# A change to a kernel

A Trainium2 kernel in raw Bass. Each change is traced through the code before it is run; then its result is given, and at the end why.

## The inputs

From the reference program:

~~~python
kernel_name = 'mk_flamingo_gated_d2_seqx_r4_fb84e5'
~~~

The reference program's inputs, by name, type and shape:

~~~text
x: float32 [16, 100, 512]
ctx_512: float32 [16, 361, 128]
g_xattn: float32 [2]
g_ffn: float32 [2]
L0_xattn_Wq: float32 [2048, 512]
L0_xattn_w_kc_q: float32 [16, 128, 384]
L0_xattn_w_kc_kv: float32 [16, 128, 128]
L0_xattn_W_qr: float32 [16, 384, 64]
L0_xattn_W_kr: float32 [16, 128, 64]
L0_xattn_Wo: float32 [512, 2048]
L0_ffn_w_gate: float32 [2048, 512]
L0_ffn_w_up: float32 [2048, 512]
L0_ffn_w_down: float32 [512, 2048]
L1_xattn_Wq: float32 [512, 512]
L1_xattn_Wkv_expand: float32 [1024, 128]
L1_xattn_Wout: float32 [512, 512]
L1_ffn_Wr: float32 [512, 7]
L1_ffn_br: float32 [7]
L1_ffn_gate_bias: float32 [7]
L1_ffn_Wup: float32 [7, 512, 512]
L1_ffn_bup: float32 [7, 512]
L1_ffn_Wgate: float32 [7, 512, 512]
L1_ffn_bgate: float32 [7, 512]
L1_ffn_Wdown: float32 [7, 512, 512]
L1_ffn_bdown: float32 [7, 512]
L1_ffn_Wsu: float32 [512, 512]
L1_ffn_bsu: float32 [512]
L1_ffn_Wsg: float32 [512, 512]
L1_ffn_bsg: float32 [512]
L1_ffn_Wsd: float32 [512, 512]
L1_ffn_bsd: float32 [512]
~~~

## The kernel

This version passes the check below. Parts that the changes do not touch are left out, as marked.

~~~python
from contextlib import ExitStack
import concourse.bass as bass
from concourse import mybir
from concourse.alu_op_type import AluOpType as ALU
F32 = mybir.dt.float32
F32R = mybir.dt.float32r
BF16 = mybir.dt.bfloat16
I32 = mybir.dt.int32
ACT = mybir.ActivationFunctionType
AX = mybir.AxisListType
B, S, D = 16, 100, 512
L, DC = 361, 128
LE = L + L % 2
KC = D // 128
EPS = 1e-5
H0, DK, CQ, R = 16, 128, 384, 64
PAIRS = H0 // 2
CB = CQ // 128
# ... lines 19 to 21 left out
NT = 400
# ... lines 23 to 32 left out
        self.ident = self.sbuf("identity", [128, 128])
# ... lines 34 to 41 left out
        self.ps = ctx.enter_context(nc.psum_tensor("banks", [128, 8, 512], F32))
    def sbuf(self, name, shape, dt=F32, ctx=None):
        return (ctx or self.ctx).enter_context(self.nc.sbuf_tensor(name, shape, dt))
    def sem(self, name):
        s = self.nc.alloc_semaphore(name)
        self.stage_sems.append(s)
        return s
# ... lines 49 to 86 left out
    nc, ps = core.nc, core.ps
# ... lines 88 to 91 left out
        def sb(name, shape, dt=F32):
            return core.sbuf(tag + name, shape, dt, own)
        def sem(name):
            return core.sem(tag + name)
# ... lines 96 to 106 left out
        rank = sb("q_rank", [2 * R, NT])
# ... lines 108 to 123 left out
        turn, kept, kv_roped = sem("turn"), sem("kept"), sem("kv_roped")
# ... lines 125 to 241 left out
        b_psum, b_done = sem("qbig_psum"), sem("qbig_roped")
# ... lines 243 to 358 left out
                def turn_probs(n, j):
                    pe.wait_ge(s_norm, n * ITEMS + j + 1)
                    if j >= 1:
                        pe.wait_ge(t_out, n * ITEMS + j)
                    for c in range(LCN):
                        mm = pe.transpose(ps[0:LC, T_BANK, c * S:(c + 1) * S],
                                          prob[:, j % 4, c * LC:(c + 1) * LC], core.ident[0:S, 0:S])
                    mm.then_inc(t_psum, 1)
# ... lines 367 to 441 left out
                def high(n, u):
                    act.wait_ge(a_psum, n * UNITS + u + 1)
                    if u >= 2:
                        act.wait_ge(b_psum, (n * UNITS + u - 1) * CB)
                    act.copy(qh[:, u % 2, :], ps[:, u % 2, 0:NT]).then_inc(a_high, 1)
# ... lines 447 to 507 left out
                def low(n, u):
                    dve.wait_ge(a_high, n * UNITS + u + 1)
                    dve.tensor_tensor(ql[:, u % 2, :], ps[:, u % 2, 0:NT], qh[:, u % 2, :].bitcast(F32),
                                      ALU.subtract).then_inc(a_low, 1)
# ... lines 512 to 593 left out
def quantised_ffn(core, w_ffn):
    nc, ps = core.nc, core.ps
    tag = "qf_"
    GATE, UP, DOWN = range(3)
    with ExitStack() as own:
        def sb(name, shape, dt=F32):
            return core.sbuf(tag + name, shape, dt, own)
        def sem(name):
            return core.sem(tag + name)
# ... lines 603 to 631 left out
        with nc.Block() as block:
# ... lines 633 to 654 left out
            def _(act):
# ... lines 656 to 667 left out
                def x_round(g):
                    act.wait_ge(n_small, 2 * g + 2)
                    for k in range(XG):
                        t = g * XG + k
                        act.activation(xn[g % 2][:, k, :], xn[g % 2][:, k, :], ACT.Identity,
                                       bias=rnd[0:S, 0:1], scale=xinv[:, t:t + 1]).then_inc(n_mul, 1)
# ... lines 674 to 776 left out
        with nc.Block() as block:
            @block.tensor
            def _(pe):
# ... lines 780 to 789 left out
                def turn(t, par, first=False):
                    pe.wait_ge(h_q, t + 1)
                    for half in range(2):
                        if not first:
                            pe.wait_ge(t_out, t * 2 + half - 1)
                        for k in range(IC // 2):
                            i = half * (IC // 2) + k
                            mm = pe.transpose(pst(half)[:, k, :], hq[:, par, i * 128:(i + 1) * 128],
                                              identb[0:S, 0:S])
                        mm.then_inc(t_psum, 1)
# ... lines 800 to 818 left out
            def _(act):
                def own_scale(t, par):
                    act.copy(gs[:, par:par + 1], gscale[:, bass.ds(t, 1)]).then_inc(gs_ready, 1)
                def widen(t, par, c):
                    act.wait_ge(gs_ready, t + 1)
                    act.wait_ge(g_psum, t * NC + c + 1)
                    act.activation(h[:, par, c * 512:(c + 1) * 512], ps[0:S, c % 2, :], ACT.Silu,
                                   scale=gs[:, par:par + 1]).then_inc(g_out, 1)
                def turn(t, par):
                    for half in range(2):
                        act.wait_ge(t_psum, t * 2 + half + 1)
                        act.copy(hqt[:, par, half * (IC // 2):(half + 1) * (IC // 2), :], pst(half)).then_inc(t_out, 1)
# ... lines 831 to 872 left out
                def add(t, par):
                    dve.wait_ge(o_psum, t + 1)
                    x = core.x[:, bass.ds(t, 1), :].rearrange("p t d -> p (t d)")
                    dve.scalar_tensor_tensor(out=x, in0=ps[0:S, 6 + par, :], scalar=oscale[:, par:par + 1],
                                             in1=x, op0=ALU.mult, op1=ALU.add).then_inc(o_add, 1)
# ... lines 878 to 890 left out
HD = D // H1
# ... lines 892 to 895 left out
def causal_attention(core, ctx_in, w_att):
    nc, ps = core.nc, core.ps
    tag = "ca_"
    with ExitStack() as own:
        def sb(name, shape, dt=F32):
            return core.sbuf(tag + name, shape, dt, own)
        def sem(name):
            return core.sem(tag + name)
# ... lines 904 to 960 left out
        with nc.Block() as block:
            @block.tensor
            def _(pe):
# ... lines 964 to 975 left out
                def turn(g, j):
                    pe.wait_ge(s_norm, g * ITEMS + j + 1)
                    if j >= 2:
                        pe.wait_ge(t_out, g * ITEMS + j - 1)
                    for h in range(HPB):
                        mm = pe.transpose(ps[0:S, 2 + j % 2, h * S:(h + 1) * S], p[:, j % 4, h, :],
                                          core.ident[0:S, 0:S])
                    mm.then_inc(t_psum, 1)
# ... lines 984 to 1056 left out
            def _(act):
# ... lines 1058 to 1067 left out
                def queries(g, c):
                    act.wait_ge(q_psum, g * KC + c + 1)
                    act.activation(qt[:, c].rearrange("p b s -> p (b s)"), ps[:, 4 + c % 2, 0:NT], ACT.Copy,
                                   scale=float(HD) ** -0.5).then_inc(q_out, 1)
                with act.Fori(0, B // GB) as g:
# ... lines 1073 to 1086 left out
                    for s in range(SLOTS):
# ... lines 1088 to 1095 left out
                        if s < ITEMS:
                            act.wait_ge(s_max, g * ITEMS + s + 1)
                            for h in range(HPB):
                                act.activation(p[:, s % 4, h, :], p[:, s % 4, h, :], ACT.Exp,
                                               bias=mx[:, s % 4, h:h + 1]).then_inc(s_exp, 1)
# ... lines 1101 to 1116 left out
            def _(dve):
                with dve.Fori(0, B // GB) as g:
                    for t in range(GB):
# ... lines 1120 to 1127 left out
                        if t >= 1:
                            dve.wait_ge(x_high, g * GB + t)
                            dve.tensor_tensor(xtl[:, :, (t - 1) * S:t * S],
                                              ps[:, 2 + (t - 1) % 2, 0:KC * S].rearrange("p (k s) -> p k s", k=KC),
                                              xth[:, :, (t - 1) * S:t * S].bitcast(F32), ALU.subtract).then_inc(x_low, 1)
                    dve.wait_ge(x_high, g * GB + GB)
                    dve.tensor_tensor(xtl[:, :, (GB - 1) * S:],
                                      ps[:, 2 + (GB - 1) % 2, 0:KC * S].rearrange("p (k s) -> p k s", k=KC),
                                      xth[:, :, (GB - 1) * S:].bitcast(F32), ALU.subtract).then_inc(x_low, 1)
                    for s in range(SLOTS):
# ... lines 1138 to 1157 left out
                        if s >= PV_AT and (s - PV_AT) % KC == 0:
                            b = (s - PV_AT) // KC
                            dve.wait_ge(m_high, g * GB + b + 1)
                            dve.scalar_tensor_tensor(out=ol[:, b % 2].rearrange("p c s -> p (c s)"),
                                                     in0=ps[:, 5, 0:KC * S], scalar=core.gates[:, 1:2],
                                                     in1=oh[:, b % 2].rearrange("p c s -> p (c s)").bitcast(F32),
                                                     op0=ALU.mult, op1=ALU.subtract).then_inc(m_low, 1)
# ... lines 1165 to 1169 left out
E = 7
EA = E + 1
MATS = 3
UP, GATE, DOWN = range(MATS)
BT = 128
BN = 2 * BT
N_TOK = B * S
ROWS = N_TOK + BT
SH_TILES = -(-N_TOK // BT)
SH = -(-SH_TILES // 2)
RB = E + (2 * N_TOK - E) // BN
# ... lines 1181 to 1186 stand in the diff
    return 2 * j if j < SH else SH_TILES + 2 * (j - SH)
def version_of(j):
    return max(0, j - SH + 1)
def first_block(v):
    return v + SH - 1 if v else 0
def expert_ffn(core, w_exp, b_exp, b_down, w_router, b_router, order, tokens, out):
    nc, ps = core.nc, core.ps
# ... lines 1194 to 1196 left out
    with ExitStack() as own:
        def sb(name, shape, dt=F32):
            return core.sbuf(tag + name, shape, dt, own)
        def sem(name):
            return core.sem(tag + name)
        raw = sb("raw_weights", [128, MATS, KC * D])
        wh, wl = sb("weights_high", [128, MATS, KC * D], F32R), sb("weights_low", [128, MATS, KC * D], F32R)
        xn = sb("xn", [S, 4, D])
        xth, xtl = sb("xn_t_high", [128, 2, KC, S], F32R), sb("xn_t_low", [128, 2, KC, S], F32R)
        xg = sb("block_rows", [128, 2, 2, D])
        xbh, xbl = sb("block_t_high", [128, 2, KC, BN], F32R), sb("block_t_low", [128, 2, KC, BN], F32R)
        uh, ul = sb("u_high", [128, KC, BN], F32R), sb("u_low", [128, KC, BN], F32R)
        gh, gl = sb("g_high", [128, KC, BN], F32R), sb("g_low", [128, KC, BN], F32R)
        sg, gm = sb("silu_gate", [128, 2, BN]), sb("g", [128, KC, BN])
# ... lines 1211 to 1219 stand in the diff
        seq = sb("order", [128, E + RB])
        logit, biased = sb("logits", [S, B, E]), sb("biased", [S, B, E])
        one, two, hit = sb("first", [S, B, E]), sb("second", [S, B, E]), sb("hit", [S, B, E])
        both, earlier = sb("chosen", [S, B, E]), sb("earlier_in_tile", [S, B, E])
        top = sb("top", [S, B])
        before, ones = sb("before", [S, S]), sb("ones", [S, 128])
# ... lines 1226 to 1232 left out
        entry = sb("entry", [S, B, 2, 2], I32)
        tab = sb("slots", [128, RT, 2], I32)
        ns = NormSems(core, tag)
# ... lines 1236 to 1241 stand in the diff
        rows_pad, out_pad, tab_pad = sem("rows_pad"), sem("out_pad"), sem("table_pad")
        step_done, d_exp, r_exp = sem("router_step"), sem("less_max"), sem("router_exp")
        chosen, ranked, moved = sem("chosen"), sem("ranked"), sem("rank_moved")
        pg_done, pg_t, pg_out, b_psum, b_add = sem("probs"), sem("probs_turned"), sem("probs_t_out"), sem("bias_psum"), sem("bias_added")
        out_init, entries, filed, tab_in = sem("out_init"), sem("entries"), sem("table_filed"), sem("table_in")
# ... lines 1247 to 1249 left out
        t_psum, xb_high, xb_low = sem("block_turned"), sem("block_high"), sem("block_low")
        u_psum, u_high, u_low = sem("u_psum"), sem("u_high"), sem("u_low")
        g_psum, g_silu, g_mul, g_high, g_low = sem("g_psum"), sem("g_silu"), sem("g_mul"), sem("g_high"), sem("g_low")
        d_psum = sem("down_psum")
        y_act, y_dve = sem("y_first"), sem("y_second")
# ... lines 1255 to 1262 stand in the diff
            return ps[:, 2:4, :].rearrange("p b (k n) -> p (b k) n", k=2)[:, :, 0:n]
        def mat(w, m):
            return w[:, m, :].rearrange("p (k d) -> p k d", k=KC)
        def bias_of(j, m, c):
            v = version_of(j)
            return bsel[:, v, m * KC + c:m * KC + c + 1]
        def scale_of(tile):
            if tile < SH_TILES:
                return core.gates[:, 3:4]
            return tab[:, tile - SH_TILES, 1:2].bitcast(F32)
        def rows_in(j):
            if j < SH:
                return xg_in[j % 2], 16 * (j // 2 + 1)
            return xr_in[j % 2], 32 * len(range(SH + (SH + j) % 2, j + 1, 2))
        def slot_uses(tile):
            return 16 * (tile // YS + 1)
        def y_wait(eng, tile):
            if tile >= YS:
                eng.wait_ge(y_added[tile % YS], slot_uses(tile - YS))
        def second_tiles(j):
# ... lines 1283 to 1289 stand in the diff
                def load(e, m):
                    sp.dma_start(raw[:, m, :], w_exp[e, m]).then_inc(w_in[m], 16)
                def rows_of(j):
                    n = tiles_of(j)
                    last = min(B - 1, (BN * j + BT * n - 1) // S)
                    for k in range(4):
                        sp.wait_ge(rows_out[k], 16 * len(range(k, last + 1, 4)))
                    if BN * j + BT * n > N_TOK:
                        sp.wait_ge(rows_pad, 16)
                    if j >= 2:
                        sp.wait_ge(t_psum, j - 1)
# ... lines 1301 to 1311 stand in the diff
                sp.dma_start(rows[N_TOK:ROWS, :], zero[:]).then_inc(rows_pad, 16)
                sp.dma_start(out[N_TOK:ROWS, :], zero[:]).then_inc(out_pad, 16)
                sp.dma_start(table.rearrange("(p j) c -> p (j c)", p=BT), tab[:].rearrange("p j c -> p (j c)")).then_inc(tab_pad, 16)
                for t in range(B):
                    sp.wait_ge(normed, t + 1)
                    sp.dma_start(rows[t * S:(t + 1) * S, :], xn[:, t % 4, :]).then_inc(rows_out[t % 4], 16)
                    if t == 5:
                        rows_of(0)
# ... lines 1320 to 1323 left out
                for g in range(4):
                    sp.wait_ge(b_add, 4 * g + 4)
                    sp.dma_start(out[4 * g * S:(4 * g + 4) * S, :].rearrange("(t s) d -> s t d", t=4),
                                 core.x[:, 4 * g:4 * g + 4, :]).then_inc(out_init, 16)
                rows_of(4)
                sp.wait_ge(owners, 2)
                for v in range(1, RB + 1):
                    e = sp.value_load(owner_i[0:1, v - 1:v], min_val=0, max_val=E - 1)
                    for m in range(MATS):
                        sp.wait_ge(w_low[m], v)
                        sp.dma_start(raw[:, m, :], w_exp[bass.ds(e, 1), m].rearrange("e p d -> p (e d)")).then_inc(w_in[m], 16)
                    if v == 1:
                        rows_of(5)
                        sp.wait_ge(filed, 16 * 2 * B)
                        sp.dma_start(tab[:].rearrange("p j c -> p (j c)"), table.rearrange("(p j) c -> p (j c)", p=BT)).then_inc(tab_in, 16)
                        rows_of(6)
            @block.scalar
            def _(act):
                def high(v, m):
                    j = first_block(v)
                    act.wait_ge(w_in[m], (v + 1) * 16)
                    if v and m == UP:
                        act.wait_ge(u_psum, j * KC)
                    elif v and m == GATE:
                        act.wait_ge(g_psum, j * KC)
                    elif v:
                        act.wait_ge(d_psum, first_tile(j))
                    act.copy(wh[:, m, :], raw[:, m, :]).then_inc(w_high[m], 1)
                def row_norm(t):
# ... lines 1353 to 1355 left out
                    act.activation(xn[:, t % 4, :], core.x[:, t, :], ACT.Identity, bias=core.nmr[:, t:t + 1],
                                   scale=core.rstd[:, t:t + 1]).then_inc(normed, 1)
                def block_high(j):
                    act.wait_ge(t_psum, j + 1)
                    act.copy(xbh[:, j % 2, :, 0:width(j)], turnb(width(j))).then_inc(xb_high, 1)
                def up_high(j):
                    n = width(j)
# ... lines 1363 to 1371 stand in the diff
                            if j * KC + c >= 2:
                                act.wait_ge(g_mul, j * KC + c - 1)
                            act.activation(sg[:, c % 2, 0:n], gateb(c, n), ACT.Silu, bias=bias_of(j, GATE, c)).then_inc(g_silu, 1)
# ... lines 1375 to 1380 stand in the diff
                    y_wait(act, tile)
                    act.activation(y[:, tile % YS, :], ps[:, 6, :], ACT.Copy, scale=scale_of(tile)).then_inc(y_act, 1)
                norm_stats_act(act, core, ns, range(B))
                act.wait_ge(ns.rstd, 6)
                row_norm(0)
                row_norm(1)
                for t in range(B):
# ... lines 1388 to 1391 left out
                        act.wait_ge(x_free, t - 1)
                    act.copy(xth[:, t % 2], ps[:, t % 2, 0:KC * S].rearrange("p (k s) -> p k s", k=KC)).then_inc(x_high, 1)
# ... lines 1394 to 1423 stand in the diff
                def step(ins):
                    done[0] += 1
                    ins.then_inc(step_done, 1)
                    dve.wait_ge(step_done, done[0])
                def low(v, m):
                    dve.wait_ge(w_high[m], v + 1)
                    dve.tensor_tensor(wl[:, m, :], raw[:, m, :], wh[:, m, :].bitcast(F32),
                                      ALU.subtract).then_inc(w_low[m], 1)
                def block_low(j):
                    n = width(j)
                    dve.wait_ge(xb_high, j + 1)
                    dve.tensor_tensor(xbl[:, j % 2, :, 0:n], turnb(n), xbh[:, j % 2, :, 0:n].bitcast(F32),
                                      ALU.subtract).then_inc(xb_low, 1)
                def up_low(j):
# ... lines 1438 to 1454 stand in the diff
                    y_wait(dve, tile)
                    dve.tensor_scalar(y[:, tile % YS, :], ps[:, 7, :], scale_of(tile), None, ALU.mult).then_inc(y_dve, 1)
                wide = [S, B, E]
                tops = top[:].unsqueeze(2).to_broadcast(wide)
                def choose():
                    dve.wait_ge(x_free, B)
                    seqs = seq[0:S, 0:E].unsqueeze(1).to_broadcast(wide)
                    step(dve.tensor_tensor(logit[:], ps[0:S, 4, 0:B * EA].rearrange("p (t e) -> p t e", t=B)[:, :, 0:E],
# ... lines 1463 to 1477 left out
                    dve.tensor_tensor(hit[:], logit[:], tops, ALU.subtract).then_inc(d_exp, 1)
                def weigh():
                    dve.wait_ge(r_exp, 1)
                    step(dve.tensor_reduce(top[:], hit[:], AX.X, ALU.add))
                    step(dve.reciprocal(top[:], top[:]))
                    step(dve.tensor_scalar(top[:], top[:], core.gates[0:S, 3:4], None, ALU.mult))
# ... lines 1484 to 1489 stand in the diff
                def place():
                    dve.wait_ge(moved, 2)
# ... lines 1492 to 1494 left out
                    step(dve.tensor_scalar(blocks[:], upto[:, :, B - 1], BN / 2 - 0.75, 1.0 / BN, ALU.add, ALU.mult))
# ... lines 1496 to 1513 left out
                    for k, which in enumerate((one, two)):
                        step(dve.tensor_tensor(hit[:], which[:], pg[:, :, 0:E], ALU.mult))
                        dve.tensor_reduce(entry[:, :, k, 1].bitcast(F32), hit[:], AX.X, ALU.add).then_inc(entries, 1)
# ... lines 1517 to 1528 left out
                def choose_biases():
                    blocks_e = [128, RB, E]
                    for k in range(2 * KC):
                        step(dve.tensor_tensor(past[:], mine[:], bias[:, 0:E, k].unsqueeze(1).to_broadcast(blocks_e), ALU.mult))
                        ins = dve.tensor_reduce(bsel[:, 1:RB + 1, k], past[:], AX.X, ALU.add)
                        if k == 2 * KC - 1:
                            ins.then_inc(bias_ready, 1)
# ... lines 1536 to 1542 stand in the diff
                dve.tensor_tensor(wrl[:], wr[:], wrh[:].bitcast(F32), ALU.subtract).then_inc(r_split, 1)
                dve.tensor_copy(bsel[:, 0, :], bias[:, E, :]).then_inc(bias_ready, 1)
                for t in range(B):
                    dve.wait_ge(x_high, t + 1)
                    dve.tensor_tensor(xtl[:, t % 2], ps[:, t % 2, 0:KC * S].rearrange("p (k s) -> p k s", k=KC),
# ... lines 1548 to 1579 stand in the diff
                    if j == 3:
# ... lines 1581 to 1594 stand in the diff
                pool.affine_select(out=before[:], in_=before[:], compare_op=ALU.is_gt, fill=0.0, base=0,
                                   pattern=[[1, S]], channel_multiplier=-1).then_inc(consts, 1)
# ... lines 1597 to 1599 left out
                def gather(j):
                    pool.wait_ge(t_psum, j - 1)
                    for i in range(2):
                        at = first_tile(j) + i - SH_TILES
                        pool.indirect_dma_start(out=xg[:, j % 2, i, :], out_offset=None, in_=rows,
                                                in_offset=bass.IndirectOffsetOnAxis(ap=tab[:, at, 0:1], axis=0)
                                                ).then_inc(xr_in[j % 2], 16)
                def add(tile):
                    if tile < SH_TILES:
                        pool.wait_ge(*((y_dve, tile // 2 + 1) if tile % 2 else (y_act, tile // 2 + 1)))
                        pool.dma_start(out[tile * BT:(tile + 1) * BT, :], y[:, tile % YS, :],
                                       accum_op=ALU.add).then_inc(y_added[tile % YS], 16)
                        return
                    j = SH + (tile - SH_TILES) // 2
                    if (tile - SH_TILES) % 2:
                        pool.wait_ge(y_dve, second_tiles(j))
                    else:
                        pool.wait_ge(y_act, j + 1)
                    pool.wait_ge(y_added[(tile - 1) % YS], slot_uses(tile - 1))
                    pool.indirect_dma_start(out=out, out_offset=bass.IndirectOffsetOnAxis(ap=tab[:, tile - SH_TILES, 0:1], axis=0),
                                            in_=y[:, tile % YS, :], in_offset=None,
                                            compute_op=ALU.add).then_inc(y_added[tile % YS], 16)
                def file(k):
                    t, c = k // 2, k % 2
                    pool.indirect_dma_start(out=table, out_offset=bass.IndirectOffsetOnAxis(ap=row[:, t, c:c + 1], axis=0),
# ... lines 1625 to 1634 stand in the diff
                    if j == ADD_FROM:
# ... lines 1636 to 1648 stand in the diff
                                           gh[:, c, 0:width(j)].bitcast(F32), ALU.subtract).then_inc(g_low, 1)
                        if j in FILE_AT:
                            n = 2 * B // len(FILE_AT) // KC
                            for k in range(n):
                                file((FILE_AT.index(j) * KC + c) * n + k)
                for tile in range(added, TILES):
                    add(tile)
                for k in range(TILES - YS, TILES):
                    pool.wait_ge(y_added[k % YS], slot_uses(k))
            @block.tensor
            def _(pe):
                passes = ((0, 0), (0, 1), (1, 0))
                def turn(j):
                    pe.wait_ge(*rows_in(j))
                    if j:
# ... lines 1664 to 1669 stand in the diff
                                              xg[:, j % 2, i, k * 128:(k + 1) * 128], core.ident[:])
                    mm.then_inc(t_psum, 1)
                def up(j):
                    n, v = width(j), version_of(j)
                    pe.wait_ge(xb_low, j + 1)
                    pe.wait_ge(w_low[UP], v + 1)
# ... lines 1676 to 1697 stand in the diff
                            for i, (a, x) in enumerate(passes):
                                mm = pe.matmul(gateb(c, n), mat((wh, wl)[a], GATE)[:, k, c * 128:(c + 1) * 128],
# ... lines 1700 to 1720 stand in the diff
                        for i, (a, m) in enumerate(((xth, wrh), (xth, wrl), (xtl, wrh))):
                            mm = pe.matmul(ps[0:S, 4, t * EA:(t + 1) * EA], a[:, t % 2, k, :], m[:, k, :],
                                           start=(k == 0 and i == 0), stop=(k == KC - 1 and i == 2))
                    mm.then_inc(x_free, 1)
                def rank():
                    pe.wait_ge(consts, 5)
                    pe.wait_ge(chosen, 1)
                    flat = both[:].rearrange("p b e -> p (b e)")
                    pe.matmul(ps[0:S, 6, 0:B * E], before[:], flat, start=True, stop=True)
                    pe.matmul(ps[:, 6, B * E:2 * B * E], ones[:], flat, start=True, stop=True).then_inc(ranked, 1)
                pe.wait_ge(r_split, 2)
                for t in range(B + 1):
                    if t < B:
# ... lines 1734 to 1736 left out
                        for k in range(KC):
                            mm = pe.transpose(ps[:, t % 2, k * S:(k + 1) * S], xn[:, t % 4, k * 128:(k + 1) * 128],
                                              core.ident[0:S, 0:S])
                        mm.then_inc(x_t, 1)
# ... lines 1741 to 1775 stand in the diff
    with ExitStack() as ctx:
        core = Core(nc, ctx)
        for half in range(2):
            latent_attention(core, half, x, ctx_512, g_xattn, g_ffn, w_pack, rope_q, rope_k, half == 0)
# ... lines 1780 to 1790 left out
def layouts(np, inputs):
# ... lines 1792 to 1795 left out
    wr = a["L0_xattn_W_qr"]
    wr = np.stack([wr, np.roll(wr, -(CQ // 2), axis=1)], 0)
    wr = wr.reshape(2, PAIRS, 2, CB, 128, R).transpose(1, 4, 0, 3, 2, 5).reshape(PAIRS, 128, -1)
# ... lines 1799 to 1812 left out
    gate, up, down = (a["L0_ffn_w_" + k].T for k in ("gate", "up", "down"))
# ... lines 1814 to 1823 left out
    bias = np.stack([np.concatenate([a["L1_ffn_" + n], a["L1_ffn_" + m][None]], 0)
# ... lines 1825 to 1827 left out
    wr = np.zeros((D, EA), np.float32)
# ... lines 1829 to 1846 left out
~~~

## The check

Each version is built for the chip and then run in the instruction-level simulator with its race detector on. The run must end, and the outputs must be finite and agree with the reference within bounds. A version can fail by a data race, a semaphore race, a deadlock, NaN or inf, wrong values, a read of memory that it has not written, or a refusal by the build. The simulator fills memory that was never written with NaN and refuses most reads of bytes that still belong to an earlier tile.

## Change 1, to the kernel above

~~~diff
--- before.py
+++ after.py
@@ -1181,6 +1181,7 @@
 RT = 2 * RB
 BLOCKS = SH + RB
 YS = 8
+PGW = 64 + EA
 def tiles_of(j):
     return SH_TILES - 2 * (SH - 1) if j == SH - 1 else 2
 def first_tile(j):
@@ -1211,9 +1212,10 @@
         y = sb("block_out", [128, YS, D])
         zero = sb("zero_rows", [128, D])
         bias, bsel = sb("biases", [128, EA, 2 * KC]), sb("block_biases", [128, RB + 1, 2 * KC])
-        bd = sb("bias_down", [EA, D])
+        bd, bdr = sb("bias_down", [PGW, D]), sb("bias_down_parts", [PGW, D], F32R)
         pg = sb("gated_probs", [S, B, EA])
-        pgt = sb("gated_probs_t", [EA, B, S])
+        pgr = sb("gated_probs_parts", [S, B, PGW], F32R)
+        pgt = sb("gated_probs_t", [PGW, B, S], F32R)
         wr = sb("router", [128, KC, EA])
         wrh, wrl = sb("router_high", [128, KC, EA], F32R), sb("router_low", [128, KC, EA], F32R)
         br = sb("router_bias", [S, 2, E])
@@ -1236,6 +1238,7 @@
         w_in = [sem(f"weights_in{m}") for m in range(MATS)]
         w_high, w_low = [sem(f"weights_high{m}") for m in range(MATS)], [sem(f"weights_low{m}") for m in range(MATS)]
         small_in, consts, tri_one = sem("small_in"), sem("consts"), sem("before_one")
+        bias_zero, bias_split, pg_zero, pg_split = sem("bias_zero"), sem("bias_split"), sem("probs_zero"), sem("probs_split")
         r_split = sem("router_split")
         normed, x_t, x_high, x_low, x_free = sem("normed"), sem("x_transposed"), sem("x_high"), sem("x_low"), sem("x_routed")
         rows_out = [sem(f"rows_out{k}") for k in range(4)]
@@ -1255,8 +1258,8 @@
         y_added = [sem(f"y_added{k}") for k in range(YS)]
         def width(j):
             return BT * tiles_of(j)
-        def upb(c, n):
-            return ps[:, c % 2, c // 2 * BN:c // 2 * BN + n]
+        def upb(j, c, n):
+            return ps[:, 6 * (j % 2) + c % 2, c // 2 * BN:c // 2 * BN + n]
         def gateb(c, n):
             return ps[:, 4 + c % 2, c // 2 * BN:c // 2 * BN + n]
         def turnb(n):
@@ -1283,7 +1286,7 @@
             return sum(tiles_of(i) - 1 for i in range(j + 1))
         BIAS_AT = (1, 2)
         FILE_AT = (1, 2, 3, 4)
-        ADD_FROM = 3
+        ADD_FROM = 4
         with nc.Block() as block:
             @block.sync
             def _(sp):
@@ -1301,11 +1304,14 @@
                     sp.dma_start(xg[:, j % 2, 0:n, :],
                                  rows[BN * j:BN * j + BT * n, :].rearrange("(i p) d -> p i d", i=n)
                                  ).then_inc(xg_in[j % 2], 16)
-                for dst, src in ((wr[:], w_router), (bias[:], b_exp), (bd[:], b_down),
+                for dst, src in ((wr[:], w_router), (bias[:], b_exp),
                                  (br[:].rearrange("p a e -> p (a e)"), b_router.rearrange("(o a) e -> o (a e)", o=1).to_broadcast([S, 2 * E])),
                                  (seq[:], order.rearrange("(o e) -> o e", o=1).to_broadcast([128, E + RB])),
                                  (entry[:], tokens)):
                     sp.dma_start(dst, src).then_inc(small_in, 16)
+                sp.wait_ge(bias_zero, 1)
+                for k in range(3):
+                    sp.dma_start(bd[32 * k:32 * k + EA, :], b_down).then_inc(small_in, 16)
                 for m in range(MATS):
                     load(E, m)
                 sp.wait_ge(consts, 2)
@@ -1363,9 +1369,9 @@
                     act.wait_ge(bias_ready, 1 if j < SH else 2)
                     for c in range(KC):
                         act.wait_ge(u_psum, j * KC + c + 1)
-                        act.activation(uh[:, c, 0:n], upb(c, n), ACT.Identity, bias=bias_of(j, UP, c)).then_inc(u_high, 1)
+                        act.activation(uh[:, c, 0:n], upb(j, c, n), ACT.Identity, bias=bias_of(j, UP, c)).then_inc(u_high, 1)
                 def gate(j):
-                    n = width(j)
+                    n, v = width(j), version_of(j)
                     for c in range(KC + 1):
                         if c < KC:
                             act.wait_ge(g_psum, j * KC + c + 1)
@@ -1375,6 +1381,13 @@
                         if c >= 1:
                             act.wait_ge(g_mul, j * KC + c)
                             act.copy(gh[:, c - 1, 0:n], gm[:, c - 1, 0:n]).then_inc(g_high, 1)
+                        if c == 1 and v and first_block(v) == j:
+                            high(v, DOWN)
+                def turn_probs(half):
+                    for k in range(2):
+                        act.wait_ge(pg_t, 2 * half + k + 1)
+                        act.copy(pgt[:, 8 * half + 4 * k:8 * half + 4 * k + 4, :].rearrange("p t s -> p (t s)"),
+                                 ps[0:PGW, 2 + k, 0:4 * S]).then_inc(pg_out, 1)
                 def first_out(j):
                     tile = first_tile(j)
                     act.wait_ge(d_psum, tile + 1)
@@ -1394,30 +1407,27 @@
                     if t in (4, 7, 10):
                         high(0, (t - 4) // 3)
                 block_high(0)
+                up_high(0)
+                act.wait_ge(d_exp, 1)
+                act.activation(hit[:], hit[:], ACT.Exp).then_inc(r_exp, 1)
+                block_high(1)
                 for j in range(BLOCKS):
-                    v = version_of(j)
-                    up_high(j)
-                    if v and first_block(v) == j:
-                        high(v, DOWN)
+                    gate(j)
                     if j == 0:
-                        act.wait_ge(d_exp, 1)
-                        act.activation(hit[:], hit[:], ACT.Exp).then_inc(r_exp, 1)
-                    if j == BIAS_AT[0]:
-                        for k in range(4):
-                            act.wait_ge(pg_t, k + 1)
-                            act.copy(pgt[:, 4 * k:4 * k + 4, :].rearrange("p t s -> p (t s)"),
-                                     ps[0:EA, 2 + k, 0:4 * S]).then_inc(pg_out, 1)
-                    nxt = j + 1 < BLOCKS and version_of(j + 1) != v
+                        turn_probs(0)
                     if j + 1 < BLOCKS:
-                        block_high(j + 1)
-                    if nxt:
-                        high(v + 1, UP)
-                    gate(j)
-                    if nxt:
-                        high(v + 1, GATE)
-                    if j >= SH and j == SH:
+                        if version_of(j + 1) != version_of(j):
+                            high(version_of(j + 1), GATE)
+                        up_high(j + 1)
+                    if j == 0:
+                        turn_probs(1)
+                    if j + 2 < BLOCKS and version_of(j + 2) != version_of(j + 1):
+                        high(version_of(j + 2), UP)
+                    if j == SH:
                         act.wait_ge(tab_in, 16)
                     first_out(j)
+                    if j + 2 < BLOCKS:
+                        block_high(j + 2)
             @block.vector
             def _(dve):
                 done = [0]
@@ -1438,17 +1448,27 @@
                     n = width(j)
                     for c in range(KC):
                         dve.wait_ge(u_high, j * KC + c + 1)
-                        dve.scalar_tensor_tensor(out=ul[:, c, 0:n], in0=upb(c, n), scalar=bias_of(j, UP, c),
+                        dve.scalar_tensor_tensor(out=ul[:, c, 0:n], in0=upb(j, c, n), scalar=bias_of(j, UP, c),
                                                  in1=uh[:, c, 0:n].bitcast(F32), op0=ALU.add,
                                                  op1=ALU.subtract).then_inc(u_low, 1)
+                        if j - 1 in BIAS_AT:
+                            add_bias(8 * BIAS_AT.index(j - 1) + KC + c)
                 def gate(j):
-                    n = width(j)
+                    n, v = width(j), version_of(j)
                     for c in range(KC):
                         dve.wait_ge(g_silu, j * KC + c + 1)
                         if j:
                             dve.wait_ge(g_low, (j - 1) * KC + c + 1)
-                        dve.scalar_tensor_tensor(out=gm[:, c, 0:n], in0=upb(c, n), scalar=bias_of(j, UP, c),
+                        dve.scalar_tensor_tensor(out=gm[:, c, 0:n], in0=upb(j, c, n), scalar=bias_of(j, UP, c),
                                                  in1=sg[:, c % 2, 0:n], op0=ALU.add, op1=ALU.mult).then_inc(g_mul, 1)
+                        if c == 1 and v and first_block(v) == j:
+                            low(v, DOWN)
+                        if j in BIAS_AT:
+                            add_bias(8 * BIAS_AT.index(j) + c)
+                def add_bias(t):
+                    dve.wait_ge(b_psum, t + 1)
+                    dve.tensor_tensor(core.x[:, t, :], core.x[:, t, :], ps[0:S, 2 + t % 2, :],
+                                      ALU.add).then_inc(b_add, 1)
                 def second_out(j):
                     tile = first_tile(j) + 1
                     dve.wait_ge(d_psum, tile + 1)
@@ -1484,6 +1504,13 @@
                     dve.tensor_scalar(pg[:, :, E:EA], pg[:, :, E:EA], core.gates[0:S, 3:4], None,
                                       ALU.mult).then_inc(pg_done, 1)
                     dve.tensor_tensor(pg[:, :, 0:E], hit[:], tops, ALU.mult).then_inc(pg_done, 1)
+                    dve.wait_ge(pg_done, 2)
+                    dve.wait_ge(pg_zero, 1)
+                    dve.tensor_copy(pgr[:, :, 0:EA], pg[:]).then_inc(pg_split, 1)
+                    dve.wait_ge(pg_split, 1)
+                    dve.tensor_copy(pgr[:, :, 32:32 + EA], pgr[:, :, 0:EA].bitcast(F32)).then_inc(pg_split, 1)
+                    dve.tensor_tensor(pgr[:, :, 64:PGW], pg[:], pgr[:, :, 0:EA].bitcast(F32),
+                                      ALU.subtract).then_inc(pg_split, 1)
                     dve.wait_ge(ranked, 1)
                     dve.tensor_copy(earlier[:].rearrange("p b e -> p (b e)"), ps[0:S, 6, 0:B * E]).then_inc(moved, 1)
                     dve.tensor_copy(count[:], ps[:, 6, B * E:2 * B * E].rearrange("p (b e) -> p e b", b=B)).then_inc(moved, 1)
@@ -1536,7 +1563,7 @@
                         else:
                             step(ins)
                 norm_stats_dve(dve, core, ns, range(B))
-                dve.wait_ge(small_in, 96)
+                dve.wait_ge(small_in, 128)
                 step(dve.tensor_copy(bsel[:, 0, :], bias[:, E, :]))
                 dve.tensor_copy(wrh[:], wr[:]).then_inc(r_split, 1)
                 dve.wait_ge(r_split, 1)
@@ -1548,32 +1575,28 @@
                                       xth[:, t % 2].bitcast(F32), ALU.subtract).then_inc(x_low, 1)
                     if t in (5, 8, 11):
                         low(0, (t - 5) // 3)
+                dve.tensor_copy(bdr[:], bd[:]).then_inc(bias_split, 1)
+                dve.wait_ge(bias_split, 1)
+                dve.tensor_tensor(bdr[32:32 + EA, :], bd[32:32 + EA, :], bdr[32:32 + EA, :].bitcast(F32),
+                                  ALU.subtract).then_inc(bias_split, 1)
                 block_low(0)
                 choose()
                 dve.wait_ge(consts, 6)
+                up_low(0)
+                weigh()
+                block_low(1)
                 for j in range(BLOCKS):
-                    v = version_of(j)
-                    nxt = j + 1 < BLOCKS and version_of(j + 1) != v
                     if j == SH:
+                        dve.wait_ge(tab_in, 16)
+                    gate(j)
+                    if j + 1 == SH:
                         dve.wait_ge(bias_ready, 2)
-                        dve.wait_ge(tab_in, 16)
-                    up_low(j)
-                    if v and first_block(v) == j:
-                        low(v, DOWN)
-                    if j == 0:
-                        weigh()
-                    if j in BIAS_AT:
-                        for t in range(8 * BIAS_AT.index(j), 8 * BIAS_AT.index(j) + 8):
-                            dve.wait_ge(b_psum, t + 1)
-                            dve.tensor_tensor(core.x[:, t, :], core.x[:, t, :], ps[0:S, 6 + t % 2, :],
-                                              ALU.add).then_inc(b_add, 1)
                     if j + 1 < BLOCKS:
-                        block_low(j + 1)
-                    if nxt:
-                        low(v + 1, UP)
-                    gate(j)
-                    if nxt:
-                        low(v + 1, GATE)
+                        if version_of(j + 1) != version_of(j):
+                            low(version_of(j + 1), GATE)
+                        up_low(j + 1)
+                    if j + 2 < BLOCKS and version_of(j + 2) != version_of(j + 1):
+                        low(version_of(j + 2), UP)
                     if j == 0:
                         place()
                         own()
@@ -1581,14 +1604,18 @@
                         choose_biases()
                     if tiles_of(j) == 2:
                         second_out(j)
+                    if j + 2 < BLOCKS:
+                        block_low(j + 2)
             @block.gpsimd
             def _(pool):
+                pool.memset(bd[:], 0.0).then_inc(bias_zero, 1)
                 pool.memset(zero[:], 0.0).then_inc(consts, 1)
                 pool.iota(tab[:].rearrange("p j c -> p (j c)"), pattern=[[0, 2 * RT]], base=N_TOK,
                           channel_multiplier=1).then_inc(tri_one, 1)
                 pool.wait_ge(tri_one, 1)
                 pool.memset(tab[:, :, 1:2].bitcast(F32), 0.0).then_inc(consts, 1)
                 pool.memset(pg[:], 1.0).then_inc(consts, 1)
+                pool.memset(pgr[:].bitcast(F32), 0.0).then_inc(pg_zero, 1)
                 pool.memset(ones[:], 1.0).then_inc(consts, 1)
                 pool.memset(before[:], 1.0).then_inc(tri_one, 1)
                 pool.wait_ge(tri_one, 2)
@@ -1625,10 +1652,10 @@
                                             in_=entry[:, t, c, :], in_offset=None).then_inc(filed, 16)
                 added = 0
                 for j in range(BLOCKS):
-                    if SH <= j + 2 < BLOCKS:
-                        if j + 2 == SH:
+                    if SH <= j + 3 < BLOCKS:
+                        if j + 3 == SH:
                             pool.wait_ge(tab_in, 16)
-                        gather(j + 2)
+                        gather(j + 3)
                     if j == FILE_AT[0]:
                         pool.wait_ge(entries, 3)
                         pool.wait_ge(tab_pad, 16)
@@ -1636,13 +1663,16 @@
                         pool.wait_ge(out_init, 64)
                         pool.wait_ge(out_pad, 16)
                     ready = first_tile(j)
-                    adds = list(range(added, min(added + (4 if j < SH else 2), ready))) if j >= ADD_FROM else []
+                    adds = list(range(added, min(added + (4 if j < SH + 1 else 2), ready))) if j >= ADD_FROM else []
                     added += len(adds)
                     if j == SH + 1:
                         for k in range(SH_TILES - YS, SH_TILES):
                             pool.wait_ge(y_added[k % YS], slot_uses(k))
                     for c in range(KC):
-                        if c < len(adds):
+                        if j > SH + 1:
+                            if c % 2 == 0 and c // 2 < len(adds):
+                                add(adds[c // 2])
+                        elif c < len(adds):
                             add(adds[c])
                         pool.wait_ge(g_high, j * KC + c + 1)
                         pool.tensor_tensor(gl[:, c, 0:width(j)], gm[:, c, 0:width(j)],
@@ -1664,6 +1694,8 @@
                         pe.wait_ge(xb_low, j)
                     if j == 2:
                         pe.wait_ge(pg_out, 4)
+                    if j - 2 in BIAS_AT:
+                        pe.wait_ge(b_add, 8 * BIAS_AT.index(j - 2) + 8)
                     for i in range(tiles_of(j)):
                         for k in range(KC):
                             mm = pe.transpose(ps[:, 2 + k // 2, k % 2 * BN + i * BT:k % 2 * BN + (i + 1) * BT],
@@ -1676,22 +1708,26 @@
                     for c in range(KC):
                         if c >= 2:
                             pe.wait_ge(u_low, j * KC + c - 1)
-                        elif j:
-                            pe.wait_ge(g_mul, (j - 1) * KC + c + 3)
+                        elif j >= 2:
+                            pe.wait_ge(g_mul, (j - 2) * KC + c + 3)
                         for k in range(KC):
                             for i, (a, x) in enumerate(passes):
-                                mm = pe.matmul(upb(c, n), mat((wh, wl)[a], UP)[:, k, c * 128:(c + 1) * 128],
+                                mm = pe.matmul(upb(j, c, n), mat((wh, wl)[a], UP)[:, k, c * 128:(c + 1) * 128],
                                                (xbh, xbl)[x][:, j % 2, k, 0:n],
                                                start=(k == 0 and i == 0), stop=(k == KC - 1 and i == 2))
                         mm.then_inc(u_psum, 1)
+                        if j - 1 in BIAS_AT:
+                            down_bias(8 * BIAS_AT.index(j - 1) + KC + c)
                 def gate(j):
                     n, v = width(j), version_of(j)
                     pe.wait_ge(w_low[GATE], v + 1)
                     for c in range(KC):
                         if c >= 2:
                             pe.wait_ge(g_silu, j * KC + c - 1)
+                        elif j and c < tiles_of(j - 1):
+                            pe.wait_ge(*((y_dve, second_tiles(j - 1)) if c else (y_act, j)))
                         elif j:
-                            pe.wait_ge(g_silu, (j - 1) * KC + c + 3)
+                            pe.wait_ge(g_silu, j * KC)
                         for k in range(KC):
                             if c == 0:
                                 pe.wait_ge(u_low, j * KC + k + 1)
@@ -1700,21 +1736,40 @@
                                                (uh, ul)[x][:, k, 0:n],
                                                start=(k == 0 and i == 0), stop=(k == KC - 1 and i == 2))
                         mm.then_inc(g_psum, 1)
+                        if j in BIAS_AT:
+                            down_bias(8 * BIAS_AT.index(j) + c)
                 def down(j):
                     v = version_of(j)
                     pe.wait_ge(w_low[DOWN], v + 1)
-                    if j:
-                        pe.wait_ge(y_act, j)
-                        pe.wait_ge(y_dve, second_tiles(j - 1))
-                    for k in range(KC):
-                        pe.wait_ge(g_low, j * KC + k + 1)
-                        for t in range(tiles_of(j)):
+                    pe.wait_ge(g_silu, (j + 1) * KC)
+                    for t in range(tiles_of(j)):
+                        for k in range(KC):
+                            if t == 0:
+                                pe.wait_ge(g_low, j * KC + k + 1)
                             for i, (a, x) in enumerate(passes):
-                                mm = pe.matmul(ps[:, 6 + t, :], (gh, gl)[x][:, k, t * BT:(t + 1) * BT],
+                                mm = pe.matmul(ps[:, 4 + t, :], (gh, gl)[x][:, k, t * BT:(t + 1) * BT],
                                                mat((wh, wl)[a], DOWN)[:, k, :],
                                                start=(k == 0 and i == 0), stop=(k == KC - 1 and i == 2))
-                            if k == KC - 1:
-                                mm.then_inc(d_psum, 1)
+                        mm.then_inc(d_psum, 1)
+                def turn_probs(half):
+                    if half == 0:
+                        pe.wait_ge(pg_split, 3)
+                        pe.wait_ge(xb_low, 2)
+                    else:
+                        pe.wait_ge(pg_out, 2)
+                    for t in range(8 * half, 8 * half + 8):
+                        mm = pe.transpose(ps[0:PGW, 2 + t // 4 % 2, t % 4 * S:(t % 4 + 1) * S],
+                                          pgr[:, t, :].bitcast(F32), core.ident[0:S, 0:S])
+                        if t % 4 == 3:
+                            mm.then_inc(pg_t, 1)
+                def down_bias(t):
+                    pe.wait_ge(pg_out, t // 4 + 1)
+                    if t % 8 == 0:
+                        pe.wait_ge(bias_split, 2)
+                        pe.wait_ge(xb_low, BIAS_AT[t // 8] + 2)
+                    if t % 8 >= 2:
+                        pe.wait_ge(b_add, t - 1)
+                    pe.matmul(ps[0:S, 2 + t % 2, :], pgt[:, t, :], bdr[:], start=True, stop=True).then_inc(b_psum, 1)
                 def route(t):
                     pe.wait_ge(x_low, t + 1)
                     for k in range(KC):
@@ -1741,35 +1796,21 @@
                     if t >= 1:
                         route(t - 1)
                 turn(0)
+                up(0)
+                rank()
+                turn(1)
                 for j in range(BLOCKS):
-                    up(j)
+                    gate(j)
                     if j == 0:
-                        rank()
-                        turn(1)
+                        turn_probs(0)
                         pe.wait_ge(moved, 2)
-                    if j == BIAS_AT[0]:
-                        pe.wait_ge(pg_done, 2)
-                        pe.wait_ge(xb_low, 2)
-                        pe.wait_ge(g_silu, KC)
-                        for t in range(B):
-                            mm = pe.transpose(ps[0:EA, 2 + t // 4, t % 4 * S:(t % 4 + 1) * S], pg[:, t, :],
-                                              core.ident[0:S, 0:S])
-                            if t % 4 == 3:
-                                mm.then_inc(pg_t, 1)
-                    if j in BIAS_AT:
-                        pe.wait_ge(y_act, j)
-                        pe.wait_ge(y_dve, second_tiles(j - 1))
-                        for t in range(8 * BIAS_AT.index(j), 8 * BIAS_AT.index(j) + 8):
-                            pe.wait_ge(pg_out, t // 4 + 1)
-                            if t >= 2:
-                                pe.wait_ge(b_add, t - 1)
-                            pe.matmul(ps[0:S, 6 + t % 2, :], pgt[:, t, :], bd[:], start=True, stop=True).then_inc(b_psum, 1)
-                    if 1 <= j and j + 1 < BLOCKS:
-                        turn(j + 1)
-                    gate(j)
-                    if j in BIAS_AT:
-                        pe.wait_ge(b_add, 8 * BIAS_AT.index(j) + 8)
+                    if j + 1 < BLOCKS:
+                        up(j + 1)
+                    if j == 0:
+                        turn_probs(1)
                     down(j)
+                    if j + 2 < BLOCKS:
+                        turn(j + 2)
 TILES = SH_TILES + RT
 def build(nc, x, ctx_512, g_xattn, g_ffn, w_pack, rope_q, rope_k, w_ffn, w_att,
           w_exp, b_exp, b_down, w_router, b_router, order, tokens, out):
~~~

### Trace

1. The diff, hunk by hunk.
- `PGW = 64 + EA` = 72.
- `bd`, `bdr`, `pgt` become 72 partitions; `pgr` is [S, 16, 72] F32R. Four semaphores are new.
- `upb` gains `j`: banks 0,1 for even j, banks 6,7 for odd j.
- `ADD_FROM` 3 to 4. `b_down` is loaded three times, at partitions 0, 32, 64, after `bias_zero`.
- ACT: reordered loop; `high(v, DOWN)` inside `gate`; `turn_probs`.
- DVE: reordered loop; `add_bias` on banks 2,3; `pgr` and `bdr` splits; `small_in` wait 128.
- Pool: two memsets; `gather(j + 3)` and its `tab_in` wait one block earlier; adds respread.
- PE: `down` writes banks 4,5; `turn_probs` and `down_bias` use banks 2,3; reordered loop.

2. Constants. B*S = 1600, so SH_TILES = 13 and SH = 7. RB = 7 + 3193 // 256 = 19 and BLOCKS = 26. Block 6 has one tile. `first_tile(4)` = 8 and `first_tile(7)` = 13.

3. Are the small loads counted right? The first tuple now has five DMAs and the loop adds three: 8 * 16 = 128, and `dve.wait_ge(small_in, 128)` asks for all of them. The three `bd` loads come after `sp.wait_ge(bias_zero, 1)`, so the memset cannot overwrite them. This closes.

4. New operands. `pgr` is zeroed by Pool (`pg_zero`) before DVE writes columns 0:8, 32:40 and 64:72, and PE waits `pg_split` 3. The transpose output covers partitions 0 to 71 and columns 0:400 of one bank. `bdr[32:40]` reads and writes at partition 32 throughout. The bias matmul has K = 72 with both operands F32R. With parts (high, high, low) against (high, low, high), where `bdr` rows 0 and 64 are the rounded copy and row 32 the remainder, the three products are the intended ones. The gaps hold zeros. Nothing here fails.

5. First trips on PE: `turn(0)`, `up(0)`, `rank`, `turn(1)`, `gate(0)`, `turn_probs(0)`, `up(1)`, `turn_probs(1)`, `down(0)`, `turn(2)`. Does `up(1)` overwrite the rank counts in bank 6? `pe.wait_ge(moved, 2)` stands before it. Does `gate(0)` overwrite the logits in bank 4? It waits `u_low`, and DVE runs `up_low(0)` after `choose()`, so the read is finished. Both are ordered.

6. Do the probability turns deadlock? `turn_probs(0)` waits `pg_split` 3 and `xb_low` 2; DVE reaches both in `weigh()` and `block_low(1)` before its loop. ACT gives `pg_out` 2 after `gate(0)`, and PE's second half waits exactly 2. ACT then runs `up_high(1)` and takes `pg_t` 3 and 4. These proceed.

7. Bias banks. `down_bias(0)` runs after gate(1) c = 0 and waits `xb_low` 3, i.e. block 2's turn has been read; `down_bias(2)` waits `b_add` 1. `turn(3)` waits `b_add` 8. The last eight span gate(2) and up(3), and `turn(4)` waits 16. Ordered.

8. Where are the down products read? `down` now writes `ps[:, 4 + t, :]`. The read in `first_out`, outside every hunk, still has `ps[:, 6, :]`, and `second_out` still has `ps[:, 7, :]`. The hunk offsets agree with this: +6, then +7, gives 1394 to 1407, so no line between was altered. `first_out(0)` therefore copies bank 6, which holds `up(1)` c = 0 and c = 2, fully written and finite. Every `y` row is wrong, which would give wrong values if the run ended.

9. Is that misread also a race? A later PE write to banks 6,7 is `up(3)`, after gate(2), whose c = 0 waits `y_act` 2 and c = 1 `y_dve` 4. Writes are ordered. DVE's `up_low(1)` c = 2 reads bank 6 with nothing ordering it against ACT's `first_out(0)`: two reads of one bank. The Trainium skill's PSUM page says two engines in the same bank and quadrant collide even when both read. Whether the race detector reports read against read cannot be told from the code, and the overlap depends on timing: `down(0)` normally finishes well after that short read.

10. Pool's block loop with the moved gather. `if SH <= j + 3 < BLOCKS:` first holds at j = 4, and there `if j + 3 == SH: pool.wait_ge(tab_in, 16)` stands at the top of the iteration. Who raises `tab_in`? Only SP's table load, issued after `sp.wait_ge(filed, 16 * 2 * B)` = 512.

11. Who raises `filed`? Only `file(k)`, 16 per call, from `if j in FILE_AT` inside Pool's c loop. `FILE_AT = (1, 2, 3, 4)` is unchanged, and n = 32 // 4 // 4 = 2. Blocks j = 1, 2, 3 each file 4 * 2 = 8: after j = 3 there are 24 calls and `filed` = 384. The calls k = 24 to 31 sit in j = 4, below the `tab_in` wait.

12. Could anything else supply the last 128? `file` is defined and called on Pool only, and the tail of the Pool loop holds only adds and waits on `y_added`. So at j = 4 Pool waits for `tab_in`, SP waits for `filed` 512, and the remaining eight files wait behind Pool. In the old loop `j + 2 == SH` meant j = 5, after the j = 4 files. The cycle closes on every schedule.

13. Does the run get as far as j = 4? Pool needs `g_high` for blocks 0 to 3, plus `entries` and `tab_pad`. Tiles 0 to 7 use eight fresh `y` slots, so `y_wait` asks for nothing before tile 8. DVE's `tab_in` wait is at j = SH = 7 and ACT's likewise. SP's `rows_of(4)` and `rows_of(5)` wait `t_psum` 3 and 4, met by `turn(2)` and `turn(3)`. Nothing printed stops it earlier.

14. Space: `bdr` adds 2048 bytes per partition and `pgr` 4608; the total cannot be formed from the printed lines.

15. Weighing. Two faults are certain: Pool and SP wait on each other at block 4, and the outputs come from banks 6,7 rather than 4,5. The deadlock comes before any output comparison, so the wrong values are never compared. A bank conflict at `first_out(0)` is possible but depends on timing and on read against read being reported. The forecast is a deadlock.

Verdict before the run: it deadlocks (chance of passing: 2 in 100).

### Result

The version failed with a data race.

~~~text
PsumBankConflict: PSUM bank conflict (core 0): Activation READ(banks) and the earlier DVE READ(banks) both use PSUM bank 6, partitions 0-31, and nothing orders them: the earlier instruction is DVE instruction #2432 and engine Activation is only synchronized with DVE instructions through #2431.
Prior Instruction I-12146 : DVE TensorScalarPtr wait:S[ex_u_high]>=7 out=[dt.float32r@ex_u_low_set+512:[[1024, 128], [1, 256]]] in=[dt.float32@banks_set+3328:[[4096, 128], [1, 256]], dt.float32@ex_block_biases_set+2:[[160, 128], [1, 1]], dt.float32@ex_u_high_set+512:[[1024, 128], [1, 256]]] op0=AluOpType.add reverse0=False op1=AluOpType.subtract reverse1=False apply_transpose=False is_tensor_scalar_addr=False is_scalar_tensor_tensor=True is_tensor_tensor_scan=False negate_second_output=False  update:S[ex_u_low]++1
Current Instruction I-10944 : ACT Activation wait:S[ex_down_psum]>=1 out=[dt.float32@ex_block_out_set:[[4096, 128], [1, 512]]] in=[dt.float32@banks_set+3072:[[4096, 128], [1, 512]], 0, dt.float32@tanh_gates_set+3:[[4, 128], [1, 1]], 0] func=ActivationFunctionType.Copy  update:S[ex_y_first]++1
~~~

## Trying a fix

Step 9 found this conflict: `banks` offset 3072 is `first_out(0)` in bank 6, and 3328 is `up_low(1)`, c = 2. Step 8's unchanged banks 6 and 7 must become 4 and 5. Steps 10 to 12's deadlock also stands, so all filing must end before block 4.

~~~diff
--- before.py
+++ after.py
@@ -1286,5 +1286,5 @@
             return sum(tiles_of(i) - 1 for i in range(j + 1))
         BIAS_AT = (1, 2)
-        FILE_AT = (1, 2, 3, 4)
+        FILE_AT = (1, 2)
         ADD_FROM = 4
         with nc.Block() as block:
@@ -1393,5 +1393,5 @@
                     act.wait_ge(d_psum, tile + 1)
                     y_wait(act, tile)
-                    act.activation(y[:, tile % YS, :], ps[:, 6, :], ACT.Copy, scale=scale_of(tile)).then_inc(y_act, 1)
+                    act.activation(y[:, tile % YS, :], ps[:, 4, :], ACT.Copy, scale=scale_of(tile)).then_inc(y_act, 1)
                 norm_stats_act(act, core, ns, range(B))
                 act.wait_ge(ns.rstd, 6)
@@ -1474,5 +1474,5 @@
                     dve.wait_ge(d_psum, tile + 1)
                     y_wait(dve, tile)
-                    dve.tensor_scalar(y[:, tile % YS, :], ps[:, 7, :], scale_of(tile), None, ALU.mult).then_inc(y_dve, 1)
+                    dve.tensor_scalar(y[:, tile % YS, :], ps[:, 5, :], scale_of(tile), None, ALU.mult).then_inc(y_dve, 1)
                 wide = [S, B, E]
                 tops = top[:].unsqueeze(2).to_broadcast(wide)
~~~

Banks 4 and 5 are read after `d_psum`, and `gate` of the next block waits for `y_act` and `y_dve` before overwriting them. With two filing blocks, n = 32 // 2 // 4 = 4, so indices 0 to 31 are filed by block 2 and `filed` reaches 512 before the `tab_in` wait at block 4. `gather(7)` still waits `t_psum` 6. The remaining risk is an ordering in left-out lines or a later fault that the race hid; a pass is likely. Chance of passing: 77 in 100.

The patched version passed the check.

The pass confirms that banks 4 and 5 are ordered and that no deadlock remains; the patched version was not run on a chip. It cures the conflict and keeps the change. It gives up filing over four blocks: blocks 1 and 2 issue sixteen calls each. "must end before block 4" is too strong: moving the `tab_in` wait, with the `gather(7)` that needs it, below block 4's files would also break the cycle. `FILE_AT` was not tested alone. The 32 files are issued before the `tab_in` wait, but nothing makes `filed` reach 512 before Pool meets that wait; it is enough that no file stands behind it.

## Why change 1 failed

The rule, from the message and the Trainium skill's PSUM page alike, is that two engines on one bank and quadrant must be ordered, reads included. Before the change `down` wrote `6 + t` and `upb` stayed in banks 0 and 1, so `first_out` shared no bank with `up_low`.

On a chip the collision depends on timing, but by the code the wrong bank is copied on every schedule (not run).

The trace in hindsight. Step 9 found the exact pair, then set it aside because read against read might not be reported and the overlap "depends on timing". The detector asks for an ordering, and the code shows that there is none: `up(1)` c = 3 waits only `u_low` 6, so `d_psum` carries no more than c = 0 and c = 1 to ACT. Step 15 repeated the error and ranked the block 4 wait cycle first, although this pair meets at block 0.

Step 9 also miscounts: gate(2) c = 1 waits `second_tiles(1)` = 2, not `y_dve` 4. Step 13's "Nothing printed stops it earlier" holds for the waits only.

The deadlock of steps 10 to 12 follows from the printed code, but no run reached it. The patched version removes it by issuing the last file in block 2, ahead of the `tab_in` wait. The wrong banks of step 8 are gone there too.

To carry over. When a change moves a matmul's output to other PSUM banks and gives the old ones to another product, check every reader of the old banks. Treat two engines' unordered accesses to one bank and quadrant as a conflict, reads against reads included, and rank faults by the block in which they are met.
